# A change to a kernel

A Trainium2 kernel in raw Bass. Each change is traced through the code before it is run; then its result is given, and at the end why.

## The inputs

From the reference program:

~~~python
kernel_name = 'mk_gnn_preln_d2_gnn_r8_4c0f3e'
~~~

The reference program's inputs, by name, type and shape:

~~~text
x: float32 [12500, 160]
src: int32 [212500]
dst: int32 [212500]
edge_attr_16: float32 [212500, 16]
edge_attr_3: float32 [212500, 3]
edge_attr_4: float32 [212500, 4]
edge_attr_64: float32 [212500, 64]
node_vec1: float32 [12500, 1]
L0_gnn_Wfc1: float32 [16, 64]
L0_gnn_Wfc2: float32 [64, 192]
L0_gnn_Wsc0: float32 [64, 64]
L0_gnn_Wsc1: float32 [32, 32]
L0_gnn_Wl1_0: float32 [64, 64]
L0_gnn_Wl1_1: float32 [32, 32]
L0_gnn_Wl2_s: float32 [96, 64]
L0_gnn_Wl2_v: float32 [96, 32]
L0_gnn_Wa: float32 [96, 1]
L1_gnn_W_skip0: float32 [64, 96]
L1_gnn_W_skip1: float32 [32, 32]
L1_gnn_W_nl0: float32 [64, 64]
L1_gnn_W_nl1: float32 [32, 32]
L1_gnn_W_fc1: float32 [64, 64]
L1_gnn_W_fc2: float32 [64, 224]
L1_gnn_W_out_s: float32 [96, 96]
L1_gnn_W_out_v: float32 [128, 32]
~~~

## The kernel

This version passes the check below. Parts that the changes do not touch are left out, as marked.

~~~python
from contextlib import ExitStack
import numpy as np
import concourse.bass as bass
from concourse import mybir
F32 = mybir.dt.float32
BF16 = mybir.dt.bfloat16
I32 = mybir.dt.int32
ALU = mybir.AluOpType
ACT = mybir.ActivationFunctionType
AX = mybir.AxisListType
P = 128
N_NODES = 12500
# ... lines 13 to 17 left out
CHUNK_TILES = 8
# ... lines 19 to 21 left out
NCOL = NCHUNK * CHUNK_TILES
HALF = CHUNK_TILES // 2
# ... lines 24 to 27 left out
NBIN = 100
ST_TILES = 2
# ... lines 30 to 32 left out
SLOTS = 4
TURN = 12
PER_TURN = 2
# ... lines 36 to 45 left out
NCHUNK0 = NTURN * PER_TURN
# ... lines 47 to 55 left out
assert PER_TURN % 2 == 0 and MID % 2 == 0 and NBLK + BLOCK_LAG <= MID_STEPS + 2 and NCHUNK % SLOTS == 0
assert NHI * NLO >= NBIN and NCOL % PIECE == 0
# ... lines 58 to 60 left out
SQRT3 = 3.0 ** 0.5
DENOM = 32.0
LN_EPS = 1e-5
class Layer:
    pass
L0 = Layer()
L0.n = 0
L0.fc_in, L0.wnum, L0.nsh, L0.meta = 16, 192, 3, 6
L0.w_cols = ((128, 160), (0, 64), (64, 128), (160, 192))
L0.w_scale = ((0, 160, 64.0 ** -0.5), (160, 192, 64.0 ** -0.5 / SQRT3))
L0.skip_cols = (64, 96)
L0.agg = 449
L0.pw = 452
# ... lines 74 to 80 stand in the diff
L1.fc_in, L1.wnum, L1.nsh, L1.meta = 64, 224, 3, 5
L1.w_cols = ((0, 224),)
L1.w_scale = ((0, 64, 1 / DENOM), (64, 128, SQRT3 / DENOM), (128, 192, 1 / DENOM), (192, 224, SQRT3 * 2.0 ** -0.5 / DENOM))
L1.skip_cols = (96, 96)
L1.agg = 640
L1.pw = 448
L1.pieces_at = 0
L1.hot0 = (288, 160)
L1.hots = [(("p", 0), 2, ("4", 1), 3, ("p", 1), 4, ("3", 0), 5, ("4", 2), 6),
           (("4", 0), 0, ("p", 0), 2, ("p", 1), 4, ("4", 2), 6, ("3", 1), 8),
           (("4", 0), 0, ("3", 2), 1, ("p", 0), 2, ("4", 1), 3, ("p", 1), 4)]
L1.out_cols = 192
L1.kchunks = [128] * 5
L1.hot_bufs, L1.prod_bufs, L1.res_bufs, L1.add_lag = 4, 3, 3, 4
L1.accs, L1.stores, L1.store_lag = 12, 4, STORE_LAG
# ... lines 96 to 110 left out
def build(nc, t, out):
    est = ExitStack()
    g = Shared()
    with est:
        def sb(name, shape, dt, ctx=est):
            return ctx.enter_context(nc.sbuf_tensor(name, shape, dt))
        def sem(name, ctx=est):
            return ctx.enter_context(nc.semaphore(name))
        def dram(name, shape, dt):
            return nc.dram_tensor(name, shape, dt, kind="Internal").ap()
        g.ps = [est.enter_context(nc.psum_tensor(f"bank{i}", [P, 512], F32)) for i in range(2)]
        g.ps2 = [est.enter_context(nc.psum_tensor(f"pair{i}", [P, 2, 512], F32)) for i in range(3)]
# ... lines 123 to 129 left out
        g.iota_n = sb("iota_n", [P, P], F32)
        g.ones_f = sb("ones_f", [P, P], F32)
        g.lower_bf = sb("lower_bf", [P, P], BF16)
        g.upper_bf = sb("upper_bf", [P, P], BF16)
        g.iota_bin = sb("iota_bin", [P, NBIN], BF16)
# ... lines 135 to 148 left out
        g.base_node = sb("base_node", [P, NST], F32)
        g.same_block = sb("same_block", [P, NST], F32)
        g.count_c = [sb(f"count_c{n}", [NHI * NLO, 1], F32) for n in range(2)]
        g.bin_start = [sb(f"bin_start{n}", [1, NBIN], F32) for n in range(2)]
        g.hi1 = sb("hi1", [P, NCOL + CHUNK_TILES], BF16)
# ... lines 154 to 208 left out
            placed.append((g.wn_v[l.n][m:V0:3, V0 + 32 * m:V0 + 32 * m + 32], t[skip]))
    fc = []
    for l, name1, name2 in ((L0, "L0_gnn_Wfc1", "L0_gnn_Wfc2"), (L1, "L1_gnn_W_fc1", "L1_gnn_W_fc2")):
        for h in range(2):
            fc.append((g.w1[l.n][h * l.fc_in:(h + 1) * l.fc_in, 64 * h:64 * h + 64], t[name1]))
            col = 0
            for a, b in l.w_cols:
                fc.append((g.w2[l.n][64 * h:64 * h + 64, col:col + b - a], t[name2][:, a:b]))
                col += b - a
    plain = [(g.wn_s[0][:, 0:S0], t["L0_gnn_Wl1_0"]), (g.wn_s[0][:, S0:], t["L0_gnn_Wsc0"]),
             (g.wn_s[1][:, L1.skip_cols[0]:], t["L1_gnn_W_nl0"]), (g.wn_s[1][:, 0:L1.skip_cols[0]], t["L1_gnn_W_skip0"])]
    return fc, plain, placed
def wide(a, n, w):
# ... lines 222 to 230 stand in the diff
    r.red = sb("bin_red", [P, CHUNK_TILES], F32)
    r.same = sb("same", [P, group * CHUNK_TILES, CHUNK_TILES], BF16)
    r.below = sb("below", [P, group * CHUNK_TILES, CHUNK_TILES], BF16)
    r.inpart = sb("inpart", [P, group * CHUNK_TILES], F32)
    r.rank_f = [sb(f"rank_f{s}", [P, CHUNK_TILES], F32) for s in range(2)]
    r.hot_made, r.hot_ready, r.rank_ready, r.prod_ready, r.summed, r.ranked, r.same_ready, r.place_here = (
        sem(x) for x in ("bin_hot_made", "bin_hot_ready", "rank_ready", "bin_prod_ready", "summed", "ranked", "same_ready",
                         "place_here"))
    return r
def bin_hot(nc, dve, r, g, c, s, free):
    bin_one_hot(dve, r, g, c, s, free)
    bin_count(nc, dve, r, c, s, free)
# ... lines 243 to 249 stand in the diff
    if free is not None:
        dve.wait_ge(r.summed, free)
    dve.wait_ge(r.hot_made, c + 1)
    with nc.allow_low_precision(reason="counts up to eight are whole in bf16"):
        dve.tensor_reduce(r.count[s][:, :], r.hot[s][:, :, :].rearrange("p k b -> p b k"), AX.X,
                          ALU.add).then_inc(r.hot_ready, 1)
def rank_products(dve, r, c, s, again):
    dve.wait_ge(r.rank_ready, c + 1)
    if again:
        dve.wait_ge(r.ranked, c * 2 - 1)
    dve.tensor_tensor(r.prod[:, :, :], r.hot[s][:, :, :],
                      r.bank[:, 0:NBIN].rearrange("p (o b) -> p o b", o=1).to_broadcast([P, CHUNK_TILES, NBIN]),
                      ALU.mult).then_inc(r.prod_ready, 1)
def rank_reduce(dve, r, c, again):
    dve.wait_ge(r.prod_ready, c + 1)
# ... lines 265 to 267 left out
def rank_add(dve, r, c, s, free):
    if free is not None:
        dve.wait_ge(r.place_here, free)
    q = s % r.group
# ... lines 272 to 274 left out
def same_in_partition(dve, r, c):
    cols = lambda a: a.rearrange("p (c k) -> p c k", c=r.group)
    group = r.hi[:, bass.ds((c + r.c0) * CHUNK_TILES, r.group * CHUNK_TILES)]
    dve.tensor_tensor(
        r.same[:, :, :].rearrange("p (c k) j -> p c k j", c=r.group),
        cols(group).rearrange("p c (k o) -> p c k o", o=1).to_broadcast([P, r.group, CHUNK_TILES, CHUNK_TILES]),
        cols(group).rearrange("p c (o j) -> p c o j", o=1).to_broadcast([P, r.group, CHUNK_TILES, CHUNK_TILES]),
        ALU.is_equal).then_inc(r.same_ready, 1)
def below_in_partition(dve, r, g, it):
    dve.wait_ge(r.same_ready, it * 3 + 1)
    dve.tensor_tensor(
        r.below[:, :, :].rearrange("p (c k) j -> p c (k j)", c=r.group),
        r.same[:, :, :].rearrange("p (c k) j -> p c (k j)", c=r.group),
        g.tri[:, :, :].rearrange("p (o k) j -> p o (k j)", o=1).to_broadcast([P, r.group, CHUNK_TILES * CHUNK_TILES]),
        ALU.mult).then_inc(r.same_ready, 1)
def count_in_partition(dve, r, it, again):
    dve.wait_ge(r.same_ready, it * 3 + 2)
    if again:
# ... lines 293 to 301 stand in the diff
    x = Shared()
    x.l = l
    if scratch is None:
        scratch = sb("table_scratch", [P, 6 * NST], F32)[:, :]
    x.iota_u, x.done, x.blk, x.part, x.part2, x.part3 = (scratch[:, n * NST:(n + 1) * NST] for n in range(6))
    x.up = sb("up", [NBLK, 1], I32)
    x.tiles_i = sb("tiles_i", [NBLK, 1], I32)
    x.tiles_c = sb("tiles_c", [NBLK, 1], F32)
    x.ends_c = sb("ends_c", [NBLK, 1], F32)
    x.count_w = sb("count_w", [NBLK, P], F32)
    x.tiles_w = sb("tiles_w", [NBLK, P], F32)
    x.iota_ready, x.tab, x.tab_mm = (sem(n) for n in ("iota_ready", "tab", "tab_mm"))
    return x
def tables_dve(dve, x, g):
# ... lines 316 to 325 left out
    then(dve.tensor_scalar(x.count_w[:, :], g.ones_f[0:NBLK, :], count[0:NBLK, :], None, ALU.mult))
    then(dve.tensor_scalar(x.tiles_w[:, :], g.ones_f[0:NBLK, :], x.tiles_c[:, :], None, ALU.mult))
    dve.wait_ge(x.tab_mm, 1)
    then(dve.tensor_copy(x.ends_c[:, :], g.ps2[0][0:NBLK, 0, 0:1]))
# ... lines 330 to 333 left out
    then(dve.tensor_copy(two(x.blk), g.ps2[0][:, :, 0:HST]))
    then(dve.tensor_scalar(two(x.part), g.ps2[2][:, :, 0:HST], -float(ST), None, ALU.mult))
    then(dve.tensor_tensor(two(x.part2), g.ps2[1][:, :, 0:HST], two(x.part), ALU.add))
# ... lines 337 to 339 left out
    then(dve.tensor_scalar(g.base_node[:, :], x.blk, float(P), None, ALU.mult))
# ... lines 341 to 345 left out
def tables_pe(pe, x, g):
    pe.wait_ge(x.tab, 6)
    pe.matmul(g.ps2[0][0:NBLK, 0, 0:1], g.upto_f[0:NBLK, 0:NBLK], x.tiles_c[:, :], start=True,
              stop=True).then_inc(x.tab_mm, 1)
    pe.wait_ge(x.tab, 8)
    for k, w in enumerate((g.ones_f[0:NBLK, :], x.count_w[:, :], x.tiles_w[:, :])):
        for h in range(2):
            last = pe.matmul(g.ps2[k][:, h, 0:HST], w, x.done[0:NBLK, h * HST:(h + 1) * HST], start=True, stop=True)
    last.then_inc(x.tab_mm, 1)
    pe.wait_ge(x.tab, 11)
def weight_tile(pe, l, g, out, hT, k):
    h = slice(64 * (k // HALF), 64 * (k // HALF) + 64)
    return pe.matmul(out, hT[h, k % HALF * P:(k % HALF + 1) * P], g.w2[l.n][h, :], start=True, stop=True)
def sort_edges(nc, t, g):
    with ExitStack() as ctx:
        def sb(name, shape, dt):
            return ctx.enter_context(nc.sbuf_tensor(f"{name}_e", shape, dt))
        used = []
        def sem(name):
            used.append(nc.alloc_semaphore(f"{name}_e"))
            return used[-1]
# ... lines 367 to 382 left out
        hi0 = sb("hi0", [P, NCOL], BF16)
        hi = [hi0, g.hi1]
# ... lines 385 to 389 left out
        by_lo = sb("by_lo", [NHI * NLO, NLO], F32)
        spread = sb("spread", [NHI * NLO, NHI, NLO], F32)
        place = [sb(f"place{s}", [P, CHUNK_TILES], I32) for s in range(SLOTS)]
        rows = [sb(f"rows{s}", [P, CHUNK_TILES, L0.width], I32) for s in range(SLOTS)]
        meta = [sb(f"meta{s}", [P, CHUNK_TILES, L0.meta], I32) for s in range(2)]
        turned = [sb(f"turned{s}", [2 * L0.fc_in, HALF * P], F32) for s in range(2)]
        hT = [sb(f"hT{s}", [P, HALF * P], F32) for s in range(2)]
        attr = sb("attr", [P, NBLK], F32)
        bn = [sb(f"bn{s}", [P, 6], F32) for s in range(2)]
        mv = [sb(f"mv{s}", [P, 2], F32) for s in range(2)]
        std = [sb(f"std{s}", [P, 1], F32) for s in range(2)]
        rstd = [sb(f"rstd{s}", [P, 1], F32) for s in range(2)]
        scale = [sb(f"scale{s}", [P, 2], F32) for s in range(2)]
# ... lines 403 to 409 stand in the diff
        hid = g.ps[1]
        w_bank = [g.ps2[0][:, 0, :], g.ps2[0][:, 1, :], g.ps2[1][:, 0, :], g.ps2[1][:, 1, :]]
        bins = [g.ps2[n][0:NHI * NLO, 0, 0:CHUNK_TILES * NLO] for n in range(2)]
        small = [g.ps2[n][:, 1, :] for n in range(2)]
        turn_bank, out_bank = g.ps2[2][:, 0, :], g.ps2[2][:, 1, :]
        NPIECE = NCOL // PIECE
        NODE_TURNS = NBLK // 2
        ns, nv = S0 + L0.skip_cols[0], V0 + L0.skip_cols[1]
        block = ctx.enter_context(nc.Block())
        def behind(fn):
            def run_(step, it, s):
                if step is not None and not 0 <= step - 1 < NCHUNK:
                    return
# ... lines 423 to 437 left out
        def _(sp):
# ... lines 439 to 452 left out
            def chunk(step, it, s):
                c = it * SLOTS + s
                if step is None or step < NCHUNK:
# ... lines 456 to 459 left out
                    sp.dma_start(turned[s % 2][:, :],
                                 lanes(t["turned0"][bass.ds(c * 2 * L0.fc_in, 2 * L0.fc_in), :], SMALL_LANES)
                                 ).then_inc(turned_here[s % 2], 16)
                    sp.dma_start(meta[s % 2][:, :, :],
                                 lanes(t["meta0"][bass.ds(c * P, P), :], SMALL_LANES)).then_inc(meta_here[s % 2], 16)
                b = nodes(2)(step, it, s)
                if b is not None:
                    _, b, q, use = b
                    sp.wait_ge(feat_ready, b + 1)
                    sp.dma_start(g.feat_tab[0][bass.ds(b * P, P), :], feat[q][:, :]).then_inc(stored[q], 16)
# ... lines 470 to 473 left out
        def _(pool):
# ... lines 475 to 478 left out
            for m in (g.ones_f, g.lower_bf, g.upper_bf):
# ... lines 480 to 482 left out
            pool.memset(g.hi1[:, NCOL:], 0.0).then_inc(s_zero, 1)
# ... lines 484 to 488 left out
            pool.iota(g.iota_bin[:, :], [[1, NBIN]], base=0, channel_multiplier=0,
# ... lines 490 to 503 left out
            pool.iota(g.iota_n[:, :], [[1, P]], base=0, channel_multiplier=0,
                      allow_small_or_imprecise_dtypes=True).then_inc(s_const, 1)
            pool.wait_ge(piece_hot, 2 * NPIECE)
            pool.iota(x.iota_u, [[1, NST]], base=0, channel_multiplier=0,
                      allow_small_or_imprecise_dtypes=True).then_inc(x.iota_ready, 1)
            def scatter(step, it, s):
# ... lines 510 to 514 left out
                for k in range(CHUNK_TILES):
                    pool.indirect_dma_start(
                        out=g.sorted_rows[0], out_offset=bass.IndirectOffsetOnAxis(ap=place[s][:, k:k + 1], axis=0),
# ... lines 518 to 522 left out
        def _(act):
# ... lines 524 to 543 left out
            def to_place(step, it, s):
                c = it * SLOTS + s
                act.wait_ge(r.ranked, c * 2 + 2)
                act.activation(place[s][:, :], r.rank_f[s % 2][:, :], ACT.Copy).then_inc(r.place_here, 1)
# ... lines 548 to 561 left out
        def _(dve):
            def digits(n):
# ... lines 564 to 567 left out
                for i, (shift, out) in enumerate(((7, hi[n][:, 0:NCOL]), (10, digit_hi), (None, digit_lo))):
# ... lines 569 to 578 left out
            def piece_hots(n):
                for i in range(NPIECE):
# ... lines 581 to 584 left out
                    dve.tensor_tensor(hot_hi[j % 2][:, :, :], wide(g.iota_bin[:, 0:NHI], PIECE, NHI),
                                      tall(digit_hi[:, cols], PIECE, NHI), ALU.is_equal)
                    dve.tensor_tensor(hot_lo[j % 2][:, :, :], wide(g.iota_bin[:, 0:NLO], PIECE, NLO),
                                      tall(digit_lo[:, cols], PIECE, NLO), ALU.is_equal).then_inc(piece_hot, 1)
            def bin_counts(n):
# ... lines 590 to 606 left out
                dve.tensor_copy(g.bin_start[n][:, :], small[n][0:1, 8:8 + NBIN]).then_inc(bin_step, 1)
# ... lines 608 to 612 left out
                              ALU.add).then_inc(masks, 1)
            digits(0)
            piece_hots(0)
            digits(1)
            piece_hots(1)
            dve.wait_ge(masks, 2)
            bin_counts(0)
            bin_counts(1)
            dve.wait_ge(s_fc, 16 * len(fc))
            for l in (L0, L1):
                for a, b, c in l.w_scale:
                    dve.tensor_scalar(g.w2[l.n][:, a:b], g.w2[l.n][:, a:b], c, None, ALU.mult).then_inc(s_scaled, 1)
            dve.wait_ge(s_in, 32)
# ... lines 626 to 631 stand in the diff
                if step is None or step >= SLOTS:
                    dve.wait_ge(rows_sent[s], CHUNK_TILES * 16 * it)
                dve.tensor_copy(rows[s][:, :, L0.sh_at:L0.sh_at + 3].bitcast(F32), meta[s % 2][:, :, 1:4].bitcast(F32))
                dve.tensor_copy(rows[s][:, :, L0.key_at:L0.key_at + 1].bitcast(F32), meta[s % 2][:, :, 4:5])
                dve.tensor_copy(rows[s][:, :, L0.idx_at:L0.idx_at + 1], meta[s % 2][:, :, 5:6]).then_inc(copied, 1)
            def node_stats(st, b, q, use):
                xb = g.x_sb[:, bass.ds(b, 1), :].rearrange("p o d -> p (o d)")
                if st is None or st >= 2:
                    dve.wait_ge(root_ready, b - 1)
                    dve.wait_ge(h_ready, b - 1)
                dve.bn_stats(bn[q][:, :], xb).then_inc(stat, 1)
                dve.wait_ge(stat, b * 2 + 1)
                settle(dve, g.passed)
# ... lines 645 to 649 left out
            def node_move(st, b, q, use):
# ... lines 651 to 662 left out
                dve.tensor_scalar(scale[q][:, :], g.attr_s[:, 0:2, bass.ds(b, 1)].rearrange("p k o -> p (k o)"),
                                  rstd[q][:, :], None, ALU.mult).then_inc(s_scaled, 1)
            def node_finish(st, b, q, use):
# ... lines 666 to 668 left out
                if st is None or st >= 2:
                    dve.wait_ge(stored[q], 16 * use)
                a8, a32 = scale[q][:, 0:1], scale[q][:, 1:2]
                dve.tensor_scalar(feat[q][:, 0:S0], out_bank[:, 0:S0], a8, None, ALU.mult)
                dve.tensor_scalar(feat[q][:, S0:D], out_bank[:, ns:ns + V0], a32, None, ALU.mult)
                xs = g.x_sb[:, bass.ds(b, 1), 0:S0].rearrange("p o d -> p (o d)")
                xv = g.x_sb[:, bass.ds(b, 1), S0:D].rearrange("p o (v m) -> p (o m) v", m=3)
                dve.scalar_tensor_tensor(xs, out_bank[:, S0:ns], a8, xs, ALU.mult, ALU.add)
                dve.scalar_tensor_tensor(xv, out_bank[:, ns + V0:ns + nv].rearrange("p (m v) -> p m v", m=3), a32, xv,
                                         ALU.mult, ALU.add).then_inc(feat_ready, 1)
            def step_(step, it, s):
                c = it * SLOTS + s
                first = step is not None and step < 1
# ... lines 682 to 687 stand in the diff
                b = nodes(0)(step, it, s)
                if b is not None:
                    node_stats(*b)
                if not first:
                    rank_reduce(dve, r, c - 1, step is None or step >= 2)
                if step is None or step < NCHUNK:
                    copy_meta(step, it, s)
                b = nodes(1)(step, it, s)
                if b is not None:
                    node_move(*b)
                if not first:
                    rank_add(dve, r, c - 1, s - 1, c - 2 if step is None or step >= 3 else None)
                b = nodes(2)(step, it, s)
# ... lines 701 to 708 left out
        def _(pe):
# ... lines 710 to 717 left out
                                       start=(i == 0 and q == 0),
                                       stop=(i == NPIECE - 1 and q == PIECE // CHUNK_TILES - 1))
                    mm.then_inc(piece_used, 1)
            def starts(n):
                pe.wait_ge(bin_step, 5 * n + 3)
                pe.matmul(small[n][0:NHI * NLO, 0:1], spread[:, :, :].rearrange("p h l -> p (h l)"),
                          g.ones_f[0:NHI * NLO, 0:1], start=True, stop=True).then_inc(start_mm, 1)
                pe.wait_ge(bin_step, 5 * n + 4)
                pe.matmul(small[n][0:1, 8:8 + NBIN], g.count_c[n][:, :], g.before_f[0:NHI * NLO, 0:NBIN],
                          start=True, stop=True).then_inc(start_mm, 1)
                pe.wait_ge(bin_step, 5 * n + 5)
            piece_sums(0)
            piece_sums(1)
# ... lines 731 to 737 stand in the diff
                pe.wait_ge(turned_here[s % 2], 16 * (it * 2 + s // 2 + 1))
                if step is None or step >= 1:
                    pe.wait_ge(hT_ready, c)
                pe.matmul(hid[:, :], g.w1[0][:, :], turned[s % 2][:, :], start=True, stop=True).then_inc(hid_ready, 1)
            def weights(step, it, s):
                c = it * SLOTS + s
                pe.wait_ge(hT_ready, c + 1)
                for n in (0, 2):
                    if step is None or step >= 1:
                        pe.wait_ge(evicted, c * 4 + n - 2)
                    for k in range(2):
                        for i in PAIRS[n:n + 2]:
                            mm = weight_tile(pe, L0, g, w_bank[i][:, k * L0.wnum:(k + 1) * L0.wnum], hT[s % 2], 2 * i + k)
# ... lines 751 to 767 left out
            def step_(step, it, s):
# ... lines 769 to 772 left out
                if step is None or step < NCHUNK:
                    if step is None or step >= 1:
                        pe.wait_ge(r.prod_ready, c)
                        count_up(pe, r, (s - 1) % 2, g.upper_bf).then_inc(r.summed, 1)
                    pe.wait_ge(r.hot_ready, c + 1)
                    count_up(pe, r, s % 2, g.lower_bf).then_inc(r.rank_ready, 1)
# ... lines 779 to 788 left out
def middle(nc, t, g):
# ... lines 790 to 802 left out
    with ExitStack() as ctx:
        def sb(name, shape, dt):
            return ctx.enter_context(nc.sbuf_tensor(f"{name}_c", shape, dt))
        def sem(name):
            return ctx.enter_context(nc.semaphore(f"{name}_c"))
# ... lines 808 to 819 left out
        turned = [sb(f"turned{h}", [2 * L1.fc_in, HALF * P], F32) for h in range(2)]
        hT = [sb(f"hT{h}", [P, HALF * P], F32) for h in range(2)]
        place = [sb(f"place{h}", [P, CHUNK_TILES], I32) for h in range(2)]
# ... lines 823 to 835 left out
        r = rank_buffers(L1, sb, sem, g, g.ps[0], g.hi1, place, 2, NCHUNK0)
        x = table_buffers(g, L1, sb, sem)
        hid = g.ps[1]
        w_bank = {0: g.ps2[0][:, 0, :], 2: g.ps2[0][:, 1, :], 1: g.ps2[0][:, 0, :], 3: g.ps2[0][:, 1, :]}
        agg_bank, res = g.ps2[1][:, 0, :], g.ps2[1][:, 1, :]
        turn_bank, out_bank = g.ps2[2][:, 0, :], g.ps2[2][:, 1, :]
        block = ctx.enter_context(nc.Block())
        @block.sync
        def _(sp):
            def load_turned(c, h):
                sp.dma_start(turned[h][:, :],
                             lanes(t["turned1"][bass.ds((c + NCHUNK0) * 2 * L1.fc_in, 2 * L1.fc_in), :], WIDE_LANES)
                             ).then_inc(turned_here[h], 16)
            def load_meta(c, h):
                sp.dma_start(meta[h][:, :, :],
                             lanes(t["meta1"][bass.ds((c + NCHUNK0) * P, P), :], SMALL_LANES)).then_inc(meta_here[h], 16)
            def load_agg(step, it, s):
# ... lines 853 to 855 left out
                sp.dma_start(agg[s][:, 0:L0.agg], g.agg_tab[0][bass.ds(b * P, P), :]).then_inc(here[s], 16)
            def store(step, it, s):
                b = it * DEEP + s
                sp.wait_ge(feat_ready, b + 1)
                sp.dma_start(g.feat_tab[1][bass.ds(b * P, P), :],
                             feat[s][:, :, :].rearrange("p h c -> p (h c)")[:, V0:V0 + D]).then_inc(stored[s], 16)
                sp.dma_start(g.skip_tab[bass.ds(b * P, P), :].rearrange("p (h c) -> p h c", h=2),
# ... lines 863 to 889 left out
        def _(pool):
            pool.iota(x.iota_u, [[1, NST]], base=0, channel_multiplier=0,
                      allow_small_or_imprecise_dtypes=True).then_inc(x.iota_ready, 1)
            def send(step, it, s):
# ... lines 894 to 898 left out
                for k in range(CHUNK_TILES):
                    pool.indirect_dma_start(
                        out=g.sorted_rows[1], out_offset=bass.IndirectOffsetOnAxis(ap=place[s][:, k:k + 1], axis=0),
# ... lines 902 to 906 left out
        def _(pe):
# ... lines 908 to 910 left out
            offsets_from_start(pe, r, g)
            hidden(0, 0)
            tables_pe(pe, x, g)
            def counts(step, it, s):
                w = chunk(step, it, s, 0)
                if w is not None:
                    c, h, n, known = w
                    if known >= 1:
                        pe.wait_ge(r.prod_ready, c)
                        count_up(pe, r, 1 - h, g.upper_bf).then_inc(r.summed, 1)
                    pe.wait_ge(r.hot_ready, c + 1)
                    count_up(pe, r, h, g.lower_bf).then_inc(r.rank_ready, 1)
# ... lines 923 to 980 left out
        def _(act):
# ... lines 982 to 997 left out
            def prepare(step, it, s):
# ... lines 999 to 1013 left out
                if w is not None:
                    c, h, n, known = w
                    act.wait_ge(r.ranked, c * 2 + 2)
                    act.activation(place[h][:, :], r.rank_f[h][:, :], ACT.Copy).then_inc(r.place_here, 1)
# ... lines 1018 to 1048 left out
        def _(dve):
# ... lines 1050 to 1089 left out
            def add_conv(step, it, s):
# ... lines 1091 to 1097 left out
                dve.tensor_tensor(c[:, 2:3], c[:, 1:2], g.attr_s[:, 2, bass.ds(b, 1)], ALU.mult).then_inc(chain, 1)
# ... lines 1099 to 1102 left out
                xs = g.x_sb[:, bass.ds(b, 1), 0:S0].rearrange("p o d -> p (o d)")
                xv = g.x_sb[:, bass.ds(b, 1), S0:D].rearrange("p o (v m) -> p (o m) v", m=3)
# ... lines 1105 to 1107 left out
            def node_stats(step, it, s):
                b = it * DEEP + s
                q = s % 2
                xb = g.x_sb[:, bass.ds(b, 1), :].rearrange("p o d -> p (o d)")
# ... lines 1112 to 1136 left out
def messages(nc, t, l, g):
    used = []
    with ExitStack() as ctx:
        def sb(name, shape, dt):
            return ctx.enter_context(nc.sbuf_tensor(f"{name}_m{l.n}", shape, dt))
        def sem(name):
            used.append(nc.alloc_semaphore(f"{name}_m{l.n}"))
            return used[-1]
        sends = l.n == 0
        rows = [sb(f"rows{s}", [P, ST_TILES, l.width], I32) for s in range(HELD)]
        feat = [sb(f"feat{s}", [P, ST_TILES, D], F32) for s in range(RING)]
        hot = [sb(f"hot{s}", [P, ST_TILES, 1 if sends else 4, P], F32) for s in range(l.hot_bufs)]
        prods = l.prod_bufs
        prod = [sb(f"prod{s}", [P, ST_TILES, l.pw], F32) for s in range(prods)]
        acc = [sb(f"acc{s}", [P, l.agg], F32) for s in range(l.accs)]
# ... lines 1152 to 1159 stand in the diff
            scaled, made = outer_ready, inner_ready
            later = [sb(f"later{h}", [P, CHUNK_TILES, L1.width], I32) for h in range(2)]
            meta = [sb(f"meta{h}", [P, CHUNK_TILES, L1.meta], I32) for h in range(2)]
            turned = [sb(f"turned{h}", [2 * L1.fc_in, HALF * P], F32) for h in range(2)]
            hT = [sb(f"hT{h}", [P, HALF * P], F32) for h in range(2)]
            place = [sb(f"place{h}", [P, CHUNK_TILES], I32) for h in range(2)]
            sq = sb("sq", [P, CHUNK_TILES, 3], F32)
            dist = [sb(f"dist{n}", [P, CHUNK_TILES], F32) for n in range(3)]
            turned_here = [sem(f"turned_here{h}") for h in range(2)]
            meta_here = [sem(f"meta_here{h}") for h in range(2)]
# ... lines 1170 to 1182 stand in the diff
                if step is not None and not 0 <= step - lag < NST:
                    return
                q = s - lag
                fn(None if step is None else step - lag, it + q // TURN if q < 0 else it, q % TURN)
            return run_
        def use(it, s, ring):
            return it * (TURN // ring) + s // ring
        def window(step, it, s, part):
            if not sends or s not in WINDOW or WINDOW[s][1] != part or (step is not None and step >= STEPS):
                return None
            j = WINDOW[s][0]
            return it * PER_TURN + j, j % 2, it * (PER_TURN // 2) + j // 2, j if step is not None and it == 0 else 99
        block = ctx.enter_context(nc.Block())
        @block.sync
        def _(sp):
            def group(step, it, s):
# ... lines 1199 to 1201 left out
                if step is None or step >= HELD:
                    sp.wait_ge(acc_ready, u + GROUP - HELD + 1)
                    settle(sp, g.passed)
                _, first = nc.values_load_multi_w_load_instructions(
                    g.first_row[0:1, bass.ds(u, GROUP)], engines=[mybir.EngineType.SP], min_val=0, max_val=E_PAD - ST,
                    skip_runtime_bounds_check_because="the table's rows are cut off there")
                for n in range(GROUP):
                    slot = (s + n) % HELD
                    sp.dma_start(rows[slot][:, :, :],
                                 lanes(g.sorted_rows[l.n][bass.ds(first[n], ST), :].rearrange(
                                     "(p k) w -> p (k w)", k=ST_TILES), WIDE_LANES)).then_inc(rows_here[slot], 16)
            turns(sp, STEPS, TURN, group, upto=NST // TURN)
        @block.gpsimd
        def _(pool):
            def gather(step, it, s):
                u = it * TURN + s
                pool.wait_ge(rows_here[s % HELD], 16 * (use(it, s, HELD) + 1))
                if step is None or step >= RING:
                    pool.wait_ge(prod_ready, u - RING + 1)
                settle(pool, g.passed)
                for k in range(ST_TILES):
                    pool.indirect_dma_start(
                        out=feat[s % RING][:, k, :], out_offset=None, in_=g.feat_tab[l.n],
                        in_offset=bass.IndirectOffsetOnAxis(ap=rows[s % HELD][:, k, l.idx_at:l.idx_at + 1], axis=0)
                    ).then_inc(feat_here[s % RING], 16)
            def send(step, it, s):
# ... lines 1228 to 1232 left out
                h, c = (j - 1) % 2, it * PER_TURN + j - 1
# ... lines 1234 to 1238 left out
                for k in (2 * i, 2 * i + 1):
                    pool.indirect_dma_start(
                        out=g.sorted_rows[1], out_offset=bass.IndirectOffsetOnAxis(ap=place[h][:, k:k + 1], axis=0),
                        in_=later[h][:, k, :], in_offset=None).then_inc(sent[h], 16)
            def step_(step, it, s):
                if step is None or step < NST:
                    gather(step, it, s)
                if sends and (step is None or step >= 6):
                    send(step, it, s)
            turns(pool, STEPS, TURN, step_, tail=6 if sends else 0, upto=NST // TURN)
            if sends:
                for h in range(2):
                    pool.wait_ge(sent[h], CHUNK_TILES * 16 * (NCHUNK0 // 2))
        @block.tensor
        def _(pe):
# ... lines 1254 to 1259 stand in the diff
            def prepare(step, it, s):
                w = window(step, it, s, 0)
                if w is not None:
                    c, h, n, known = w
                    if known >= 1:
                        pe.wait_ge(r.prod_ready, c)
                        count_up(pe, r, 1 - h, g.upper_bf).then_inc(r.summed, 1)
                    pe.wait_ge(r.hot_ready, c + 1)
                    count_up(pe, r, h, g.lower_bf).then_inc(r.rank_ready, 1)
                    pe.wait_ge(hT_ready, c + 1)
                    hidden(1 - h, n + h)
                for part, at in ((1, 1), (2, 4)):
# ... lines 1272 to 1281 left out
            def sums(step, it, s):
                u = it * TURN + s
                out = res[s % l.res_bufs]
                pe.wait_ge(hot_ready, u + 1)
                pe.wait_ge(scaled, u + 1)
                pe.wait_ge(made, u + 1)
                if step is None or step >= l.res_bufs:
                    pe.wait_ge(acc_ready, u - l.res_bufs + 2)
                if sends:
                    for k in range(ST_TILES):
                        mm = pe.matmul(out[:, 0, :], hot[s % l.hot_bufs][:, k, 0, :], prod[s % prods][:, k, 0:l.agg],
                                       start=(k == 0), stop=(k == ST_TILES - 1))
                    mm.then_inc(sum_ready, 1)
# ... lines 1295 to 1297 left out
                for k in range(ST_TILES):
                    for q in range(4):
# ... lines 1300 to 1310 left out
                        bank, col = col // 320, col % 320
                        dst = out[:, bank, col:col + n]
                        if q > 0 and d > 1:
                            dst = dst.rearrange("p (n c) -> p n c", n=per)
                        mm = pe.matmul(dst, hot[s % l.hot_bufs][:, k, q, :], rhs, start=(k == 0 and col == 0),
                                       stop=(k == ST_TILES - 1), skip_group_check=True)
                mm.then_inc(sum_ready, 1)
# ... lines 1318 to 1321 left out
            if sends:
                pe.wait_ge(r.prod_ready, NCHUNK0)
                count_up(pe, r, (NCHUNK0 - 1) % 2, g.upper_bf).then_inc(r.summed, 1)
        @block.scalar
        def _(act):
            def scale_hot(step, it, s):
                u = it * TURN + s
                act.wait_ge(hot_ready, u + 1)
                if step is None or step >= l.hot_bufs:
                    act.wait_ge(sum_ready, u - l.hot_bufs + 1)
                for k in range(ST_TILES):
                    for q in range(3):
                        ins = act.activation(hot[s % l.hot_bufs][:, k, 1 + q, :], hot[s % l.hot_bufs][:, k, 0, :], ACT.Copy,
                                             scale=rows[s % HELD][:, k, l.sh_at + q:l.sh_at + q + 1].bitcast(F32))
                ins.then_inc(hot_scaled, 1)
            def outer(step, it, s):
                u = it * TURN + s
                act.wait_ge(part_ready, u * 2 + 1)
                if step is None or step >= prods:
                    act.wait_ge(sum_ready, u - prods + 1)
# ... lines 1342 to 1347 left out
            def load_turned(c, h):
                act.dma_start(turned[h][:, :],
                              lanes(t["turned1"][bass.ds(c * 2 * L1.fc_in, 2 * L1.fc_in), :], WIDE_LANES)
# ... lines 1351 to 1355 left out
            def load_meta(c, h):
                act.dma_start(meta[h][:, :, :],
                              lanes(t["meta1"][bass.ds(c * P, P), :], SMALL_LANES)).then_inc(meta_here[h], 16)
            def prepare(step, it, s):
# ... lines 1360 to 1370 left out
                for part, at in ((1, 3), (2, 5)):
                    w = window(step, it, s, at)
                    if w is not None:
# ... lines 1374 to 1386 left out
                        if part == 2:
                            act.wait_ge(r.ranked, c * 2 + 2)
                            act.activation(place[h][:, :], r.rank_f[h][:, :], ACT.Copy).then_inc(r.place_here, 1)
            def store(step, it, s):
# ... lines 1391 to 1394 left out
                act.wait_ge(acc_ready, done + 1 if step is None or done < NST else NST + 1)
                settle(act, g.passed)
                _, fields = nc.values_load_multi_w_load_instructions(
                    g.table[0:1, bass.ds(u + STORE_LAG - l.store_lag, l.stores), :].rearrange("p u c -> p (u c)"),
                    engines=[mybir.EngineType.Activation], min_val=0, max_val=SPARE,
                    skip_runtime_bounds_check_because="the table holds block numbers and flags")
                for n in range(l.stores):
# ... lines 1402 to 1406 left out
                    act.dma_start(g.agg_tab[l.n][bass.ds(fields[2 * n] * P, P), :], acc[q][:, :],
# ... lines 1408 to 1413 left out
                prepare(step, it, s)
                store(step, it, s)
            if sends:
                for c in range(2):
                    load_turned(c, c)
                    load_meta(c, c)
                hidden_act(0, 0)
            turns(act, STEPS, TURN, step_, tail=l.store_lag, upto=NST // TURN)
            for s in range(l.accs):
                act.wait_ge(acc_stored[s], 16 * ((NST - s + l.accs - 1) // l.accs))
            if sends:
                for h in range(2):
                    act.wait_ge(turned_here[h], 16 * (NCHUNK0 // 2 + 2 - h))
# ... lines 1427 to 1432 stand in the diff
                bin_hot(nc, dve, r, g, 0, 0, None)
            dve.memset(acc[l.accs - 1][:, :], 0.0).then_inc(acc_ready, 1)
            def prepare(step, it, s):
                w = window(step, it, s, 0)
                if w is not None:
                    c, h, n, known = w
                    dve.wait_ge(meta_here[h], 16 * (n + 1))
                    e3 = meta[h][:, :, 0:3].bitcast(F32)
                    if known >= 1:
                        dve.wait_ge(norm, c * 2)
                    dve.tensor_tensor(sq[:, :, :], e3, e3, ALU.mult).then_inc(norm, 1)
                    if WINDOW[s][0] == 0:
                        same_in_partition(dve, r, c)
# ... lines 1446 to 1476 left out
                        dve.wait_ge(sent[h], CHUNK_TILES * 16 * n)
                    dve.tensor_copy(later[h][:, :, L1.key_at:L1.key_at + 1].bitcast(F32), meta[h][:, :, 3:4])
                    dve.tensor_copy(later[h][:, :, L1.idx_at:L1.idx_at + 1], meta[h][:, :, 4:5])
                    dve.wait_ge(inverse, c + 1)
                    dve.tensor_tensor(later[h][:, :, L1.sh_at:L1.sh_at + 3].bitcast(F32), meta[h][:, :, 0:3].bitcast(F32),
                                      dist[2][:, :].rearrange("p (k o) -> p k o", o=1).to_broadcast([P, CHUNK_TILES, 3]),
                                      ALU.mult).then_inc(copied, 1)
            def one_hots(step, it, s):
                u = it * TURN + s
                dve.wait_ge(rows_here[s % HELD], 16 * (use(it, s, HELD) + 1))
                if step is None or step >= l.hot_bufs:
                    dve.wait_ge(sum_ready, u - l.hot_bufs + 1)
                    if not sends:
# ... lines 1490 to 1496 stand in the diff
                w = rows[s % HELD][:, :, 0:l.wnum].bitcast(F32)
                f, out_p = feat[s % len(feat)], prod[s % prods]
                def scalars(wcol, pcol, d):
                    return dve.tensor_tensor(
                        out_p[:, :, pcol:pcol + 64 * d].rearrange("p k (q c) -> p k q c", q=2)[:, :, :, 0:32],
                        w[:, :, wcol:wcol + 64].rearrange("p k (q c) -> p k q c", q=2),
                        f[:, :, 0:S0].rearrange("p k (q c) -> p k q c", q=2), ALU.mult)
                def vectors(wcol, pcol, m0, m1, d):
                    n = m1 - m0
                    return dve.tensor_tensor(
                        out_p[:, :, pcol:pcol + 32 * d * n].rearrange("p k (m c) -> p k m c", m=n)[:, :, :, 0:32],
                        w[:, :, wcol:wcol + 32].rearrange("p k (o c) -> p k o c", o=1).to_broadcast([P, ST_TILES, n, 32]),
                        f[:, :, S0 + 32 * m0:S0 + 32 * m1].rearrange("p k (m c) -> p k m c", m=n), ALU.mult)
                return w, f, scalars, vectors
            def first_products(step, it, s):
# ... lines 1512 to 1514 left out
                if step is None or step >= prods:
                    dve.wait_ge(sum_ready, u - prods + 1)
# ... lines 1517 to 1531 left out
            def other_products(step, it, s):
# ... lines 1533 to 1535 left out
                if sends:
                    half = part[s % 2]
                    vectors(0, 0, 0, 3, 1)
                    scalars(32, 96, 1).then_inc(prod_ready, 1)
# ... lines 1540 to 1545 left out
                else:
# ... lines 1547 to 1549 left out
                    vectors(160, p0 + 32, 2, 3, 1).then_inc(prod_ready, 1)
            def add_up(step, it, s):
                u = it * TURN + s
                q = s % l.accs
                dve.wait_ge(sum_ready, u + 1)
                dve.wait_ge(acc_ready, u + 1)
                if step is None or step >= l.accs:
                    dve.wait_ge(acc_stored[q], 16 * use(it, s, l.accs))
                prev, same = acc[(s - 1) % l.accs], g.same_block[:, bass.ds(u, 1)]
                n = res[0].shape[1]
                half = lambda a: a[:, :].rearrange("p (h c) -> p h c", h=n)
                dve.scalar_tensor_tensor(half(acc[q]), half(prev), same, res[s % l.res_bufs], ALU.mult, ALU.add).then_inc(acc_ready, 1)
            def step_(step, it, s):
# ... lines 1563 to 1565 left out
                stage(l.add_lag, add_up)(step, it, s)
                stage(2, other_products)(step, it, s)
            turns(dve, STEPS, TURN, step_, tail=l.add_lag, upto=NST // TURN)
            if sends:
                dve.wait_ge(r.summed, NCHUNK0)
                dve.tensor_copy(g.bin_start[1][:, :], r.bank[0:1, 0:NBIN]).then_inc(r.summed, 1)
                dve.wait_ge(r.summed, NCHUNK0 + 1)
    clear(nc, used)
def node_sums(nc, l, g, extra):
# ... lines 1575 to 1582 left out
    with ExitStack() as ctx:
        def sb(name, shape, dt):
            return ctx.enter_context(nc.sbuf_tensor(f"{name}_s{l.n}", shape, dt))
        def sem(name):
            return ctx.enter_context(nc.semaphore(f"{name}_s{l.n}"))
# ... lines 1588 to 1602 left out
        def _(sp):
            def step_(step, it, s):
                b = it * DEEP + s
                if step is None or step < NBLK:
                    if step is None or step >= DEEP:
                        sp.wait_ge(e.done, b - DEEP + 1)
                    sp.dma_start(e.agg[s][:, 0:l.agg], g.agg_tab[l.n][bass.ds(b * P, P), :]).then_inc(e.here[s], 16)
# ... lines 1610 to 1614 left out
        def _(pe):
            e.pe_first(pe)
            def trans(step, it, s):
# ... lines 1618 to 1623 left out
                for k, n in enumerate(l.kchunks):
                    mm = pe.transpose(g.ps2[s % 2][0:n, k // 4, (k % 4) * P:(k % 4 + 1) * P],
                                      e.agg[s][:, k * P:k * P + n], g.ident[:, :])
                mm.then_inc(e.t_ready, 1)
            def product(step, it, s):
# ... lines 1629 to 1632 left out
                for k, n in enumerate(l.kchunks):
                    mm = pe.matmul(g.ps[s % 2][:, 0:l.out_cols], e.aggT[s % 2][0:n, k, :], g.w_out[l.n][0:n, k, :],
# ... lines 1635 to 1641 left out
        def _(act):
            def move(step, it, s):
# ... lines 1644 to 1648 left out
                ins = act.activation(e.aggT[s % 2][:, 0:min(full, 4), :],
                                     g.ps2[s % 2][:, 0, 0:min(full, 4) * P].rearrange("p (k c) -> p k c", c=P), ACT.Copy)
                if l.n == 1:
                    ins = act.activation(e.aggT[s % 2][:, 4, :], g.ps2[s % 2][:, 1, 0:P], ACT.Copy)
# ... lines 1653 to 1666 left out
def node_sums1(nc, out, g):
    l = L1
    def extra(e, sb, sem):
# ... lines 1670 to 1677 left out
        def load(sp, step, it, s):
# ... lines 1679 to 1681 left out
            sp.dma_start(skip[s][:, :], g.skip_tab[bass.ds(b * P, P), :]).then_inc(e.here[s], 16)
# ... lines 1683 to 1688 left out
        def finish(dve, step, it, s):
# ... lines 1690 to 1694 left out
            dve.tensor_tensor(pre[s % 2][:, :], g.ps[s % 2][:, 0:192], skip[s][:, :], ALU.add).then_inc(pre_ready, 1)
# ... lines 1696 to 1705 left out
            dve.tensor_tensor(y[s][:, :], res_sb[s % 2][:, :], g.x_sb[:, bass.ds(b, 1), :].rearrange("p o d -> p (o d)"),
# ... lines 1707 to 1711 left out
        def store(sp, step, it, s):
            b = it * DEEP + s
            sp.wait_ge(e.done, b + 1)
            sp.dma_start(out[bass.ds(b * P, P), :], y[s][:, :]).then_inc(stored[s], 16)
# ... lines 1716 to 1731 left out
def kernel(**inputs):
# ... lines 1733 to 1750 left out
    turned1 = np.concatenate([_turned(a["edge_attr_64"]), np.ones((6 * L1.fc_in, HALF * P), np.float32)])
# ... lines 1752 to 1758 left out
~~~

## The check

Each version is built for the chip and then run in the instruction-level simulator with its race detector on. The run must end, and the outputs must be finite and agree with the reference within bounds. A version can fail by a data race, a semaphore race, a deadlock, NaN or inf, wrong values, a read of memory that it has not written, or a refusal by the build. The simulator fills memory that was never written with NaN and refuses most reads of bytes that still belong to an earlier tile.

## Change 1, to the kernel above

~~~diff
--- before.py
+++ after.py
@@ -74,7 +74,7 @@
 L0.ones_at, L0.outer_at, L0.inner_at = 160, 161, 353
 L0.out_cols = 161
 L0.kchunks = [128] * 4
-L0.hot_bufs, L0.prod_bufs, L0.res_bufs, L0.add_lag = 4, 4, 4, 4
+L0.hot_bufs, L0.prod_bufs, L0.res_bufs, L0.add_lag = 4, 4, 3, 4
 L0.accs, L0.stores, L0.store_lag = 6, 2, 6
 L1 = Layer()
 L1.n = 1
@@ -222,9 +222,10 @@
     return a.rearrange("p (o b) -> p o b", o=1).to_broadcast([P, n, w])
 def tall(a, n, w):
     return a.rearrange("p (k o) -> p k o", o=1).to_broadcast([P, n, w])
-def rank_buffers(l, sb, sem, g, bank, hi, place, group=HALF, c0=0):
+def rank_buffers(l, sb, sem, g, bank, hi, place, group=HALF, c0=0, iota=None):
     r = Shared()
     r.l, r.bank, r.hi, r.place, r.group, r.c0 = l, bank, hi, place, group, c0
+    r.iota = g.iota_bin[:, :] if iota is None else iota
     r.hot = [sb(f"bin_hot{s}", [P, CHUNK_TILES, NBIN], BF16) for s in range(2)]
     r.count = [sb(f"bin_count{s}", [P, NBIN], BF16) for s in range(2)]
     r.prod = sb("bin_prod", [P, CHUNK_TILES, NBIN], F32)
@@ -243,7 +244,7 @@
 def bin_one_hot(dve, r, g, c, s, free):
     if free is not None:
         dve.wait_ge(r.prod_ready, free)
-    dve.tensor_tensor(r.hot[s][:, :, :], wide(g.iota_bin[:, :], CHUNK_TILES, NBIN),
+    dve.tensor_tensor(r.hot[s][:, :, :], wide(r.iota, CHUNK_TILES, NBIN),
                       tall(r.hi[:, bass.ds((c + r.c0) * CHUNK_TILES, CHUNK_TILES)], CHUNK_TILES, NBIN),
                       ALU.is_equal).then_inc(r.hot_made, 1)
 def bin_count(nc, dve, r, c, s, free):
@@ -293,9 +294,11 @@
         dve.wait_ge(r.ranked, it * 2 * r.group)
     dve.tensor_reduce(r.inpart[:, :], r.below[:, :, :], AX.X, ALU.add).then_inc(r.same_ready, 1)
     dve.wait_ge(r.same_ready, it * 3 + 3)
-def offsets_from_start(pe, r, g):
-    pe.matmul(r.bank[:, 0:NBIN], g.ones_f[0:1, :], g.bin_start[r.l.n][:, :], start=True, stop=False,
-              skip_group_check=True)
+def offsets_from_start(pe, r, g, first=True):
+    return pe.matmul(r.bank[:, 0:NBIN], g.ones_f[0:1, :], g.bin_start[r.l.n][:, :], start=first, stop=False,
+                     skip_group_check=True)
+def iota_to(pe, g, out, n):
+    return pe.matmul(out, g.ones_f[0:1, :], g.iota_n[0:1, 0:n], start=True, stop=True, skip_group_check=True)
 def count_up(pe, r, s, which):
     return pe.matmul(r.bank[:, 0:NBIN], which[:, :], r.count[s][:, :], start=False, stop=True, skip_group_check=True)
 def table_buffers(g, l, sb, sem, scratch=None):
@@ -403,7 +406,8 @@
         node_h = [sb(f"node_h{s}", [P, D], F32) for s in range(2)]
         node_hT = [sb(f"node_hT{s}", [P, 2, P], F32) for s in range(2)]
         feat = [sb(f"feat{s}", [P, D], F32) for s in range(2)]
-        r = rank_buffers(L0, sb, sem, g, g.ps[0], hi0, place)
+        r = rank_buffers(L0, sb, sem, g, g.ps[0], hi0, place, iota=g.ps[0][:, P:P + NBIN])
+        iota_made = sem("iota_made")
         x = table_buffers(g, L0, sb, sem, scratch[:, :].bitcast(F32))
         fc, plain, placed = weight_loads(t, g)
         all_w = 16 * (len(plain) + len(placed))
@@ -626,6 +630,7 @@
             for k, c in enumerate((64.0 ** -0.5, 32.0 ** -0.5, 96.0 ** -0.5)):
                 dve.tensor_scalar(g.attr_s[:, k, :], attr[:, :], c, None, ALU.mult).then_inc(s_scaled, 1)
             dve.wait_ge(s_scaled, 9)
+            dve.wait_ge(iota_made, 1)
             def copy_meta(step, it, s):
                 c = it * SLOTS + s
                 dve.wait_ge(meta_here[s % 2], 16 * (it * 2 + s // 2 + 1))
@@ -682,6 +687,8 @@
                 if step is not None and step == NODE_TURNS * SLOTS + 4:
                     tables_dve(dve, x, g)
                 if step is None or step < NCHUNK:
+                    if not first:
+                        dve.wait_ge(r.rank_ready, c)
                     bin_hot(nc, dve, r, g, c, s % 2, c - 1 if step is None or step >= 2 else None)
                 if not first:
                     rank_products(dve, r, c - 1, (s - 1) % 2, step is None or step >= 2)
@@ -731,7 +738,8 @@
             pe.wait_ge(s_const, 8)
             for n in range(2):
                 starts(n)
-            offsets_from_start(pe, r, g)
+            iota_to(pe, g, r.iota, NBIN)
+            offsets_from_start(pe, r, g, first=False).then_inc(iota_made, 1)
             pe.wait_ge(s_scaled, 9)
             def hidden(step, it, s):
                 c = it * SLOTS + s
@@ -1152,8 +1160,8 @@
         rows_here = [sem(f"rows_here{s}") for s in range(HELD)]
         feat_here = g.feat_here[l.n]
         acc_stored = [sem(f"acc_stored{s}") for s in range(l.accs)]
-        hot_ready, hot_scaled, prod_ready, sum_ready, acc_ready = (
-            sem(x) for x in ("hot_ready", "hot_scaled", "prod_ready", "sum_ready", "acc_ready"))
+        hot_ready, hot_scaled, prod_ready, sum_ready, acc_ready, iota_made = (
+            sem(x) for x in ("hot_ready", "hot_scaled", "prod_ready", "sum_ready", "acc_ready", "iota_made"))
         if sends:
             part = [sb(f"part{s}", [P, ST_TILES, S0 + V0], F32) for s in range(2)]
             part_ready, inner_ready, outer_ready = (sem(x) for x in ("part_ready", "inner_ready", "outer_ready"))
@@ -1170,13 +1178,15 @@
             sent = g.sent[0]
             hid_ready, hT_ready, w_ready, evicted, norm, root_ready, inverse, copied = (
                 sem(x) for x in ("hid_ready", "hT_ready", "w_ready", "evicted", "norm", "root_ready", "inverse", "copied"))
-            r = rank_buffers(L1, sb, sem, g, g.ps2[2][:, 0, :], g.hi1, place, PER_TURN)
+            iota = g.ps2[1][:, 1, 0:P]
+            r = rank_buffers(L1, sb, sem, g, g.ps2[2][:, 0, :], g.hi1, place, PER_TURN, iota=iota[:, 0:NBIN])
             hid = g.ps2[2][:, 1, :]
             w_bank = {i: g.ps2[0][:, n % 2, :] for n, i in enumerate(PAIRS)}
             res = [b[:, 0:l.agg].rearrange("p (o c) -> p o c", o=1)
-                   for b in (g.ps[0], g.ps[1], g.ps2[1][:, 0, :], g.ps2[1][:, 1, :])]
+                   for b in (g.ps[0], g.ps[1], g.ps2[1][:, 0, :])]
         else:
             scaled, made = hot_scaled, prod_ready
+            iota = g.ps[0][:, 0:P]
             res = [g.ps2[2 - s][:, :, 0:l.agg // 2] for s in range(l.res_bufs)]
         def stage(lag, fn):
             def run_(step, it, s):
@@ -1254,6 +1264,7 @@
             def hidden(h, n):
                 pe.wait_ge(turned_here[h], 16 * (n + 1))
                 pe.matmul(hid[:, :], g.w1[1][:, :], turned[h][:, :], start=True, stop=True).then_inc(hid_ready, 1)
+            iota_to(pe, g, iota, P).then_inc(iota_made, 1)
             if sends:
                 offsets_from_start(pe, r, g)
                 hidden(0, 0)
@@ -1427,6 +1438,7 @@
                     act.wait_ge(meta_here[h], 16 * (NCHUNK0 // 2 + 1))
         @block.vector
         def _(dve):
+            dve.wait_ge(iota_made, 1)
             if sends:
                 for s in range(prods):
                     dve.memset(prod[s][:, :, l.ones_at:l.ones_at + 1], 1.0)
@@ -1490,7 +1502,7 @@
                         dve.wait_ge(hot_scaled, u - l.hot_bufs + 1)
                 for k in range(ST_TILES):
                     ins = dve.tensor_scalar(
-                        hot[s % l.hot_bufs][:, k, 0, :], g.iota_n[:, :], g.base_node[:, bass.ds(u, 1)],
+                        hot[s % l.hot_bufs][:, k, 0, :], iota, g.base_node[:, bass.ds(u, 1)],
                         rows[s % HELD][:, k, l.key_at:l.key_at + 1].bitcast(F32), ALU.add, ALU.is_equal)
                 ins.then_inc(hot_ready, 1)
             def forms(s):
~~~

### Trace

1. Hunks in order.
- `L0.res_bufs` 4 to 3: the L0 `res` ring and its `acc_ready` wait.
- `rank_buffers` gains `r.iota`, default `g.iota_bin`.
- `bin_one_hot` reads `r.iota`.
- `offsets_from_start` takes `first` and returns the matmul. New `iota_to` writes `ones_f[0:1,:]`ᵀ × `iota_n[0:1,0:n]` with `start=True`.
- `sort_edges`: `r.iota = g.ps[0][:, 128:228]`, same bank as `r.bank`. New semaphore `iota_made`.
- DVE waits `iota_made >= 1` before the loop.
- DVE waits `r.rank_ready >= c` before `bin_hot` when not first.
- PE: `iota_to`, then `offsets_from_start(first=False).then_inc(iota_made, 1)`.
- `messages`: new semaphore `iota_made`.
- L0 `iota = g.ps2[1][:, 1, 0:128]`, dropped from `res`. L1 `iota = g.ps[0][:, 0:128]`.
- `messages` PE: `iota_to(...).then_inc(iota_made, 1)` first.
- `messages` DVE waits `iota_made >= 1` first.
- `one_hots` reads `iota` from PSUM instead of `g.iota_n`.

2. Operand legality. `iota_to` has lhsT [1,128] fp32 and rhs [1,n] fp32, out [128,n] fp32 with n = 100 or 128, inside one bank; its dtypes and K=1 equal those of `offsets_from_start`. `bin_one_hot` has one PSUM input (fp32 iota) and one SBUF input (bf16 `r.hi`). `one_hots` has one PSUM tensor and two SBUF fp32 pointer scalars. The Trainium skill, PSUM — Partial Sum Buffer, allows VectorE one tensor input from PSUM, read at any dtype. Both instructions are inside that limit and write SBUF.

3. Source of the iota. Is `g.iota_n` written before `iota_to` reads it? Pool writes it with `.then_inc(s_const, 1)`, and the next Pool increment printed is `x.iota_ready`, so it is the last printed `s_const` increment. PE runs `pe.wait_ge(s_const, 8)` before `starts(n)` and `iota_to`. The earlier increments are left out, so the count of 8 cannot be formed. With `channel_multiplier=0`, row 0 holds 0..127; times ones, every partition gets 0..n-1, the values of `iota_bin` and `iota_n`.

4. Written-bits in `sort_edges`. Does `start=False` on the offsets add onto stale data? The same page states that a first matmul clears the bits over the whole 2 KiB bank on the quadrants it writes, and a matmul without the flag overwrites where the bit is clear. `iota_to` writes 128 partitions of `g.ps[0]`, so all four quadrants are cleared and columns 128..227 are set. The offsets matmul writes columns 0..99, finds clear bits, overwrites and sets them. `count_up` has `start=False` and adds on 0..99 only, leaving 128..227 alone. Both carry `skip_group_check=True`. The Trainium skill, TensorE: Matmul & The Clock Gate, states that matmuls start and end in program order, so the increment on the offsets matmul also covers `iota_to`. `iota_made >= 1` therefore orders both writes before DVE's first read.

5. Bank `g.ps[0]` in the `sort_edges` loop: DVE now reads it in `bin_one_hot(c)`, PE writes it in two `count_up`s per step. Counts: `rank_ready` = c+1 after lower(c), `summed` = c after upper(c-1), `hot_ready` = c+1 after `bin_count(c)`, `prod_ready` = c after `rank_products(c-1)`.
- PE step c: wait `prod_ready >= c`, upper(c-1), wait `hot_ready >= c+1`, lower(c).
- DVE step c: wait `rank_ready >= c`, `bin_one_hot(c)`, `bin_count(c)`, `rank_products(c-1)`.
- c=0: the read follows `iota_made`; lower(0) waits `hot_ready >= 1`, and `bin_count(0)` waits `hot_made >= 1`. Read before write.
- c=1: the new wait `rank_ready >= 1` puts the read after lower(0). upper(0) waits `prod_ready >= 1`; lower(1) waits `hot_ready >= 2`.
- c=5: `rank_ready >= 5` covers lower(4) and, by matmul order, upper(3). upper(4) waits `prod_ready >= 5`, lower(5) `hot_ready >= 6`.
- c=NCHUNK-1: same pattern; step NCHUNK has no `bin_hot`.

6. Is upper(c-1) ordered after `bin_one_hot(c)`? `prod_ready` reaches c on `rank_products(c-1)`, issued after `bin_count(c)`, before which stands `dve.wait_ge(r.hot_made, c + 1)`. `hot_made` rises on completion of `bin_one_hot(c)`, so the read has ended before `rank_products(c-1)` starts. The chain `hot_made`, `prod_ready` closes this, and `hot_made`, `hot_ready` closes lower(c).

7. Can the new wait deadlock or be ambiguous? lower(c-1) needs `hot_ready >= c` (DVE step c-1) and `prod_ready >= c-1` (`rank_products(c-2)`, DVE step c-1). Both precede the wait in DVE order. PE then has to reach its step c-1; other PE work ahead of it (lines 769 to 772 and 779 to 788) is left out. The printed dependences of `hidden` and `weights` are on DMA and ACT counts (`turned_here`, `hT_ready`, `evicted`). `rank_products(c-1)` waits the same `rank_ready >= c` later in step c, with only `bin_hot(c)` between, so a cycle would need PE's step c-1 to need `hot_ready >= c+1`; it waits `hot_ready >= c`. lower(c) cannot increment before the wait passes, as it needs `bin_count(c)`; the value c has one meaning.

8. `messages`, L0 banks. `res`: `ps[0]`, `ps[1]`, `ps2[1][:,0]`. `w_bank`: both banks of `ps2[0]`. `r.bank`, `hid`: both banks of `ps2[2]`. `iota`: `ps2[1][:,1]`, written once by `iota_to` and read only by DVE after `iota_made >= 1`. The following `offsets_from_start` keeps `first=True` and clears bits only in `ps2[2][:,0]`. `bin_one_hot` and `one_hots` share the iota bank but are both DVE reads. The earlier use of that bank as `w_bank[3]` lies in the previous block.

9. The ring of 3. TURN = 12 and 12 % 3 = 0, so `s % 3` equals u % 3 across turns. `acc_ready` is 1 after the memset and u+2 after `add_up(u)`. `sums(u)` waits `acc_ready >= u - 3 + 2`: u=3 waits 2, `add_up(0)`, reader of slot 0; u=12 waits 11, `add_up(9)`, slot 0; u=NST-1 waits NST-2, `add_up(NST-4)`. Each is the slot's last reader.
Deadlock with `add_lag` 4? `add_up(u-3)` runs at DVE step u+1 and needs `sum_ready >= u-2`. `other_products(u)` runs at step u+2, after it. `one_hots(v)` waits `sum_ready >= v-3`: for v ≤ u+1 that is `sums(u-3)`, and `first_products` with `prods` 4 waits no more. So DVE reaches `add_up(u-3)` without `sums(u)`. The lag of `sums` against `prepare` on PE is left out. Since `sums(u)` already needs products of unit u, made around step u+2, the tighter wait is on earlier DVE work and adds no printed cycle.

10. `messages`, L1. `res = g.ps2[2 - s]` for s = 0..2 takes all six pair banks; `iota = g.ps[0][:, 0:128]` is a separate bank. No printed line of the `not sends` path writes `g.ps[0]` after `iota_to`. Its earlier use as `r.bank` in `middle` and later use in `node_sums` are other blocks, and each `messages` call rewrites its own iota with `start=True`. `middle` keeps the default `g.iota_bin` and `first=True`. `iota_made` goes through the local `sem`, joins `used`, gets one increment and is cleared by `clear(nc, used)`. One more semaphore per phase; the total cannot be formed.

11. Weighing. No printed line gives a fault. The riskiest new access is `bin_one_hot` reading `g.ps[0][:, 128:228]` in the bank that `count_up` writes; `dve.wait_ge(r.rank_ready, c)` orders it after earlier writes and PE's waits on `hot_ready` and `prod_ready` order it before later ones. Remaining risk: a deadlock from the 3-slot ring through unprinted lags, or a builder objection to `start=False` on the offsets. The forecast is a pass.

Verdict before the run: it passes the check (chance of passing: 77 in 100).

### Result

The version passed the check. It also gave the right result on a Trainium2 chip.

## Why change 1 passed

A near version failed with a data race:

~~~text
PsumBankConflict: PSUM bank conflict (core 0): DVE READ(bank0) and the earlier PE WRITE(bank0) both use PSUM bank 0, partitions 0-31, and nothing orders them: the earlier instruction is PE instruction #422 and engine DVE is only synchronized with PE instructions through #421.
Prior Instruction I-2967 :  PE Matmult out=[dt.float32@bank0_set:[[512, 128], [1, 100]]] in=[dt.float32@bin_start0_set:[[100, 1], [1, 100]], dt.float32@ones_f_set:[[128, 1], [1, 128]]] start_tensor_calc=False stop_tensor_calc=False tile_size=(32, 128) tile_position=(0, 0) 
[cut]
~~~

From that version to this one:

~~~diff
--- before.py
+++ after.py
@@ -296,6 +296,6 @@
     dve.wait_ge(r.same_ready, it * 3 + 3)
 def offsets_from_start(pe, r, g, first=True):
-    pe.matmul(r.bank[:, 0:NBIN], g.ones_f[0:1, :], g.bin_start[r.l.n][:, :], start=first, stop=False,
-              skip_group_check=True)
+    return pe.matmul(r.bank[:, 0:NBIN], g.ones_f[0:1, :], g.bin_start[r.l.n][:, :], start=first, stop=False,
+                     skip_group_check=True)
 def iota_to(pe, g, out, n):
     return pe.matmul(out, g.ones_f[0:1, :], g.iota_n[0:1, 0:n], start=True, stop=True, skip_group_check=True)
@@ -739,6 +739,6 @@
             for n in range(2):
                 starts(n)
-            iota_to(pe, g, r.iota, NBIN).then_inc(iota_made, 1)
-            offsets_from_start(pe, r, g, first=False)
+            iota_to(pe, g, r.iota, NBIN)
+            offsets_from_start(pe, r, g, first=False).then_inc(iota_made, 1)
             pe.wait_ge(s_scaled, 9)
             def hidden(step, it, s):
~~~

The weak place is `g.ps[0]` in `sort_edges`. `bin_one_hot` now reads `r.iota = g.ps[0][:, P:P + NBIN]`, columns 128 to 227. The offsets matmul writes `r.bank[:, 0:NBIN]`, columns 0 to 99 of the same bank. The deciding rule is in the Trainium skill, PSUM — Partial Sum Buffer: two engines on one bank and quadrant collide even at disjoint columns. The message applies the same rule.

The near version had `iota_to(pe, g, r.iota, NBIN).then_inc(iota_made, 1)`, with the offsets matmul after it and no increment on that matmul. `dve.wait_ge(iota_made, 1)` then covered the iota write alone. The message names I-2967, 100 columns from `bin_start0` and `ones_f` with `start_tensor_calc=False`: the offsets matmul, PE #422, while DVE was synchronized only through #421, likely `iota_to`. The read is cut from the message; it is likely the first `bin_one_hot`.

This version has `offsets_from_start(pe, r, g, first=False).then_inc(iota_made, 1)`, made possible by `return pe.matmul(...)`. The Trainium skill, TensorE: Matmul & The Clock Gate, states that matmuls end in program order, so this increment covers both writes. Inside the loop, `dve.wait_ge(r.rank_ready, c)` orders the read after earlier `count_up` writes, and PE's waits on `hot_ready` and `prod_ready` put it before later ones. The near version on a chip: not run.

The trace in hindsight. Step 4 decided it: the increment on the offsets matmul orders both writes before DVE's first read, which is what the near version lacked. Steps 5 and 6 closed the loop's accesses to that bank. Step 11 ranked the loop highest, while the near version failed at the entry.

Resting on left-out lines: step 3 (the `s_const` count of 8), step 7 (other PE work, and who increments `hT_ready` and `evicted`), step 9 (the lag of `sums`), step 10 (unprinted L1 lines and the semaphore total). The pass settles both doubts of step 11: the 3-slot `res` ring did not deadlock, and the build accepted `start=False` on the offsets.

To carry over. When a VectorE operand moves into spare columns of a PSUM bank that matmuls also write, check that the semaphore before each read covers every earlier matmul into that bank and quadrant, not only the one that wrote the columns read. With several matmuls in a row into that bank, the increment belongs on the last of them or on a later matmul or drain.
